# A change to a kernel

A Trainium2 kernel in raw Bass for eight cores. Each change is traced through the code before it is run; then its result is given, and at the end why.

## The inputs

From the reference program:

~~~python
kernel_name = 'mk_conv_preact_d2_conv_nchw96_61ad1a'
~~~

The reference program's inputs, by name, type and shape, before any split over the cores:

~~~text
x: float32 [2, 96, 96, 96]
L0_conv_W_in: float32 [96, 384]
L0_conv_b_in: float32 [384]
L0_conv_w_dw: float32 [192, 1, 3, 3]
L0_conv_b_dw: float32 [192]
L0_conv_A_log: float32 [768, 16]
L0_conv_Dp: float32 [768]
L0_conv_W_x: float32 [768, 38]
L0_conv_W_delta: float32 [6, 768]
L0_conv_b_delta: float32 [768]
L0_conv_ln_g: float32 [192]
L0_conv_ln_b: float32 [192]
L0_conv_W_out: float32 [192, 96]
L1_conv_xw: float32 [256, 96]
L1_conv_xb: float32 [256]
L1_conv_bcw: float32 [512, 96]
L1_conv_bcb: float32 [512]
L1_conv_dw: float32 [256, 96]
L1_conv_db: float32 [256]
L1_conv_yw: float32 [256, 256]
L1_conv_yb: float32 [256]
L1_conv_mw: float32 [256, 1024]
L1_conv_mb: float32 [256]
L1_conv_gw: float32 [256, 1024]
L1_conv_gb: float32 [256]
L1_conv_ow: float32 [96, 256]
L1_conv_ob: float32 [96]
~~~

## The kernel

This version passes the check below. Parts that the changes do not touch are left out, as marked.

~~~python
from contextlib import ExitStack
import concourse.bass as bass
from concourse import mybir
F32, F32R = mybir.dt.float32, mybir.dt.float32r
ALU = mybir.AluOpType
ACT = mybir.ActivationFunctionType
C, H, W = 96, 96, 96
L = H * W
D = 192
N = 16
EPS = 1e-5
BATCHES, CORES = 2, 8
QUARTERS = CORES // BATCHES
R4 = 4 * W
NR = L // R4
HH = H // 2
PW = W + 2
XR = 5
XB = (HH + 2) // XR
Z_EARLY = 3
SET_AT = {NR // 2 - 5: 0, NR // 2 - 2: 1}
T = 512
TB = T // 128
NCH = L // T
KT = 4 * D // 128
# ... lines 26 to 40 left out
SC_RING = 12
H_RING, DBU_RING = 3, 3
LAT = 256
NPASS = LAT // 128
NDIR = 4
DIRS = (0, 2, 1, 3)
SW = 2 * R4
NS = L // SW
HRING, CRING = 6, 2
LQ = L // QUARTERS
PIECES = 6
TM = LQ // PIECES
# ... lines 53 to 59 stand in the diff
    ctx = ExitStack()
    with ctx:
        def sb(name, shape):
            return ctx.enter_context(nc.sbuf_tensor(name, shape, F32))
        def sem(name):
            return ctx.enter_context(nc.semaphore(name))
# ... lines 66 to 72 left out
        mf_d = nc.dram_tensor("mf_d", [128, 8 * 2 * LAT], F32).ap()
        cst = sb("cst", [128, K_END])
# ... lines 75 to 79 left out
        one = cst[:, K_ONE:K_ONE + 1]
        picked = ctx.enter_context(nc.sbuf_tensor("picked", [128, 2 * NDIR * PIECES], mybir.dt.uint32))
        wz = sb("wz", [C, D])
        wzs = sb("wzs", [C, D])
        bzs = sb("bzs", [128, 2])
        taps = sb("taps", [128, 2, 9])
        vec = sb("vec", [128, 8])
        wx = sb("wx", [128, 2, 3, XC])
        wdl = sb("wdl", [97, KT * 128])
        aneg = sb("aneg", [128, N * KT])
        dps = sb("dps", [128, 2, 4])
        dsum = sb("dsum", [128, 2])
# ... lines 92 to 96 left out
        gn = sb("gn", [C, 8])
        b1t = sb("b1t", [128, 8])
        b1s = sb("b1s", [128, 8])
        nb1 = sb("nb1", [128, 2])
        zero = sb("zero", [128, 1])
        ybt = sb("ybt", [128, 2])
        bmt = sb("bmt", [128, 4])
# ... lines 104 to 109 stand in the diff
            out_ = []
            for n in sizes:
                out_.append(arena[:, at:at + n])
                at += n
            assert at <= ARENA, at
            return out_
        def part_at(name, at, shape):
            return nc.alloc_sbuf_tensor_at(name, shape, F32R, offset=arena_at + 4 * at).ap()
        (xr,) = lay(0, [L])
        xr = xr[0:C, :]
        p_xp, p_wa, p_wi, p_x2, p_ac, p_us, p_z = lay(L, [PW * PW, 9 * 128, D, 2 * (HH + 2) * PW, 2 * HH * W, 2 * R4, 4 * T])
        p_wa = p_wa[0:C + 1, :].rearrange("p (t d) -> p t d", t=9)
        p_xp = p_xp[0:C + 1, :].rearrange("p (h w) -> p h w", w=PW)
        p_wi = p_wi[0:C + 1, :]
        p_x2 = p_x2.rearrange("p (s h w) -> p s h w", s=2, w=PW)
# ... lines 125 to 137 stand in the diff
        taps_hi, taps_lo = (part_at(f"taps_{i}", at_taps + i * 9 * 128, [C + 1, 9, 128]) for i in range(2))
        assert at_taps + 2 * 9 * 128 <= ARENA
        (dt, du, dbu, h, bb, ab, uu, ee, ww, ll, xd, ys, sc) = lay(0, [
# ... lines 141 to 154 left out
        o_sq = o_sq.rearrange("p (q j t) -> p q j t", q=2, j=2)
        o_n = o_n.rearrange("p (q j t) -> p q j t", q=N_RING, j=2)
        o_g, o_z = (v.rearrange("p (q j t) -> p q j t", q=q, j=2) for v, q in ((o_g, G_RING), (o_z, LATE_RING)))
# ... lines 158 to 168 stand in the diff
        m_w = m_w.rearrange("p (k m) -> p k m", k=8)
        w_hi, w_lo = (part_at(f"w_{i}", at_first + (1 + i) * WEIGHTS, [128, 8, 2 * LAT]) for i in range(2))
        late = lay(0, [PIECE] * (PIECES + 2 * YRING - 4))
        *x_early, y_early = (v.rearrange("p (k t) -> p k t", k=NDIR) for v in early)
        late = [v.rearrange("p (k t) -> p k t", k=NDIR) for v in late]
# ... lines 174 to 183 left out
        c_hi, c_lo = (part_at(f"c_{i}", at_first + 2 * PIECE + i * LAT, [C, LAT]) for i in range(2))
        assert 2 * PIECE + 2 * LAT <= WEIGHTS
        bank = [ctx.enter_context(nc.psum_tensor(f"bank{i}", [128, T], F32)) for i in range(8)]
        P, DA, Y, MIX = bank[0:2], bank[2:4], bank[4:7], bank[7]
        WB = bank[6:8]
# ... lines 189 to 200 stand in the diff
        stats_mean = sem("stats_mean")
        group_psum = sem("group_psum")
        group_spread = sem("group_spread")
        group_deviation = sem("group_deviation")
        z_weights = sem("z_weights")
# ... lines 206 to 210 left out
        conv_weights_in = sem("conv_weights_in")
        conv_weights_ready = sem("conv_weights_ready")
        pads_zeroed = sem("pads_zeroed")
        edge_in = sem("edge_in")
        padded_ready = sem("padded_ready")
# ... lines 216 to 227 left out
        A_exped = sem("A_exped")
# ... lines 229 to 274 left out
        l1_psum = sem("l1_psum")
        l1_gate = sem("l1_gate")
        l1_bgate = sem("l1_bgate")
        l1_v = sem("l1_v")
# ... lines 279 to 306 left out
        def wait(eng, semaphore, count):
            if count > 0:
                eng.wait_ge(semaphore, count)
# ... lines 310 to 337 left out
        scans += [(1, d, s) for s in range(NS) for d in range(1, NDIR)]
        turn_of = {scan: n for n, scan in enumerate(scans)}
        first_half = turn_of[0, NDIR - 1, NS - 1] + 1
        copies = [scan for scan in scans if scan[1] >= 2]
        copy_of = {scan: n for n, scan in enumerate(copies)}
# ... lines 343 to 348 stand in the diff
            for turn in range(NCH + LAST_LAG):
                for lag, stage in stages:
                    if 0 <= turn - lag < NCH:
                        stage(turn - lag)
        LOADS = 18
# ... lines 354 to 373 stand in the diff
                    base = (2 * way + g) * D
                    loads.append((wx[:, g, 2 * way, :], wxp[base:base + 128, :]))
                    loads.append((wx[64 * way:64 * way + 64, g, 1, :], wxp[base + 128:base + D, :]))
# ... lines 377 to 386 stand in the diff
                sp.dma_start(z_d[0:128, at], p_z[:, c % 2, 0, :]).then_inc(z_stored[c % 2], 16)
                sp.dma_start(z_d[128:D, at], p_z[0:64, c % 2, 1, :]).then_inc(z_stored[c % 2], 16)
            def store_set(set_):
                if set_ == 0:
                    sp.wait_ge(sets_silu, 2)
                    for half in range(2):
                        sp.dma_start(u_d[128:D, half * HH * W:(half + 1) * HH * W],
                                     p_ac[64 * half:64 * half + 64, 0, :, :].rearrange("p h w -> p (h w)")) \
                            .then_inc(sets_stored, 16)
                else:
                    for half in range(2):
                        sp.wait_ge(sets_silu, 3 + half)
# ... lines 399 to 406 stand in the diff
                for q in range(2):
                    r = r2 * 2 + q
                    for c in z_with(r):
                        store_z(c)
                    sp.wait_ge(silu_done, r + 1)
# ... lines 412 to 418 stand in the diff
            for q in range(2):
                sp.wait_ge(z_stored[q], 32 * NCH // 2)
            barrier(sp, 0)
            def load_u(m):
# ... lines 423 to 425 left out
                for to, of in ((u[:, 0, :], u_d[0:128, fwd]), (u[0:64, 1, :], u_d[128:D, fwd]),
                               (u[:, 2, :], u_d[0:128, bwd]), (u[64:128, 3, :], u_d[128:D, bwd])):
                    sp.dma_start(to, of).then_inc(u_in[m % 2], 16)
# ... lines 429 to 431 left out
            def store_y(c):
# ... lines 433 to 436 left out
                sp.dma_start(yf_d[128:D, at], ys[0:64, 2, :]).then_inc(y_stored, 16)
                sp.dma_start(yb_d[128:D, at], ys[64:128, 2, :]).then_inc(y_stored, 16)
# ... lines 439 to 456 left out
            def load_sums(c):
                at, q = bass.ds(post[c] * T, T), in_slot(c)
                wait(sp, post_sum, 2 * (c - IN_RING + 1))
                if post[c] in (0, NCH - 1):
                    sp.wait_ge(y_stored, 64 * NCH)
                back = bass.ds(L - T - post[c] * T, T)
                for i, (of, where) in enumerate(((u_d, at), (yf_d, at), (yb_d, back))):
                    sp.dma_start(o_in[:, q, i, 0, :], of[0:128, where]).then_inc(post_in[q], 16)
                    sp.dma_start(o_in[0:64, q, i, 1, :], of[128:D, where]).then_inc(post_in[q], 16)
            sp.wait_ge(y_stored, 64 * (NCH - 1))
            sp.wait_ge(du_ready, KT * NCH)
            sp.wait_ge(xdbl_psum, NCH)
# ... lines 469 to 474 left out
            def load_late(c):
                at, late = bass.ds(post[c] * T, T), c % LATE_RING
                wait(sp, post_gated, 2 * (c - LATE_RING + 1))
                sp.dma_start(o_z[:, late, 0, :], z_d[0:128, at]).then_inc(post_z_in[late], 16)
                sp.dma_start(o_z[0:64, late, 1, :], z_d[128:D, at]).then_inc(post_z_in[late], 16)
                sp.dma_start(xr[:, at], x[0, :, at]).then_inc(post_z_in[late], 16)
# ... lines 481 to 493 stand in the diff
                sp.wait_ge(l1_stored[q], len(scans) // HRING * 16)
            barrier(sp, 3)
# ... lines 496 to 501 left out
        def _(pool):
            pool.memset(p_xp, 0.0).then_inc(pads_zeroed, 1)
            pool.wait_ge(taps_high, 1)
            pool.tensor_tensor(taps_lo, p_wa, taps_hi.bitcast(F32), ALU.subtract).then_inc(taps_split, 1)
# ... lines 506 to 511 left out
            def times_u(m, i):
                pool.wait_ge(dt_ready, KT * m + i + 1)
                wait(pool, dBu_ready, N * (m - 1))
                pool.tensor_tensor(du[:, m % 2, i, :], dt[:, m % 2, i, :], u_of(m, i), ALU.mult).then_inc(du_ready, 1)
# ... lines 516 to 555 left out
            def gather(to, rows, column, arrived):
                numbers = bass.IndirectOffsetOnAxis(ap=picked[0:to.shape[0], column:column + 1], axis=0)
                pool.indirect_dma_start(to, None, rows, numbers).then_inc(arrived, 16)
            def gather_states(ct, s):
                wait(pool, y_split, 2 * NDIR * (s - YRING + 1))
# ... lines 561 to 563 left out
            for q in range(HRING):
                pool.wait_ge(l1_stored[q], 16 * len(range(q, first_half, HRING)))
                wait(pool, x1_columns_stored[q % 2], 16 * (NR // 2))
# ... lines 567 to 574 left out
            for s in range(1, PIECES):
                gather_first_half(s)
                gather_states(1, s)
# ... lines 578 to 586 stand in the diff
            def group_std(i):
                act.wait_ge(group_psum, 2 * i + 2)
# ... lines 589 to 594 stand in the diff
                for j, n_ in halves:
                    act.activation(p_z[0:n_, c % 2, j, :], ZP[c % 2][j][0:n_, :], ACT.Silu, bias=bzs[0:n_, j:j + 1]) \
                        .then_inc(z_silu, 1)
            def silu_set(set_):
                for half in range(2):
# ... lines 600 to 620 stand in the diff
                    if r2 * 2 + q + 1 < NR // 2:
                        high_rows(r2 * 2 + q + 1)
                    for c in z_with(r2 * 2 + q):
                        silu_z(c)
                    wait(act, u_stored[q], 16 * r2)
                    act.wait_ge(conv_psum, r2 * 2 + q + 1)
                    act.activation(p_us[:, q, :], bank[q][:, 0:R4], ACT.Silu, bias=vec[:, 6:7]).then_inc(silu_done, 1)
# ... lines 628 to 630 left out
            def copy_xdbl(m):
# ... lines 632 to 634 left out
                act.copy(xd[0:XC, :], MIX[0:XC, :]).then_inc(xdbl_copied, 1)
            def reverse_rest(m):
                act.wait_ge(u_in[m % 2], 64 * (m // 2 + 1))
                act.copy(uu[64:128, m % 2, 1, :], uu[64:128, m % 2, 3, ::-1]).then_inc(u_reversed, 1)
            def copy_c(m):
# ... lines 640 to 642 left out
                act.copy(cct[:, m % 3, :, :], turned).then_inc(C_turned, 1)
# ... lines 644 to 713 left out
            def one_over_deviation(c):
                act.wait_ge(post_var, c + 1)
                wait(act, post_norm, 2 * (c - 1))
                act.activation(o_rs[:, c % 2, :], bank[2 + c % 2][:, :], ACT.Ln, bias=eps).then_inc(post_ln, 1)
                act.wait_ge(post_ln, c + 1)
                act.activation(o_rs[:, c % 2, :], o_rs[:, c % 2, :], ACT.Exp, scale=-0.5).then_inc(post_rstd, 1)
            def scale_norm(c):
                wait(act, post_out, c - N_RING + 1)
                for j, n_ in halves:
                    act.wait_ge(post_norm, 2 * c + j + 1)
                    act.activation(o_n[0:n_, c % N_RING, j, :], o_g[0:n_, c % G_RING, j, :], ACT.Identity,
                                   bias=vec[0:n_, 4 + j:5 + j], scale=vec[0:n_, 2 + j:3 + j]).then_inc(post_scaled, 1)
# ... lines 726 to 731 left out
            def gates(ct, r):
                i, at = ct * NR + r, slice(r * R4, (r + 1) * R4)
                psum = bank[i % 2 * 3]
                act.wait_ge(l1_psum, 3 * i + 1)
                act.activation(l_a[ct][:, at], psum[:, 0:R4], ACT.Sigmoid, bias=nb1[:, ct:ct + 1], scale=-1.0)
                wait(act, l1_bgate, i - 1)
                act.activation(l_sg[:, i % 2, :], psum[:, 0:R4], ACT.Sigmoid, bias=b1s[:, ct:ct + 1]).then_inc(l1_gate, 1)
            def copy_columns(ct, d, s):
                n = copy_of[ct, d, s]
                act.wait_ge(l1_v, (ct + 1) * NR)
                act.wait_ge(l1_gate, (ct + 1) * NR)
                if n >= CRING:
# ... lines 744 to 759 stand in the diff
            act.wait_ge(merge_weights_in, 16)
            for i in range(2 * NDIR):
                act.copy(w_hi[:, i, :], m_w[:, i, :]).then_inc(weight_high, 1)
            act.wait_ge(weight_split, 2 * NDIR)
            act.copy(c_hi, c_weights).then_inc(c_weight_high, 1)
            def high_x(m):
                act.wait_ge(merge_x1_in[m], 16 * NDIR)
                wait(act, merge_c_psum, 2 * NDIR * m)
                act.copy(x_hi, m_x[m]).then_inc(x1_high, 1)
            high_x(0)
            barrier(act, 3)
            def high_part(m):
                wait(act, merge_psum, 4 * (m - 1))
                for n, (ct, k) in enumerate(parts):
                    act.wait_ge(merge_y, 2 * NDIR * m + n + 1)
                    act.copy(y_hi[m % 2][:, n, :], m_y[ct][m % YRING][:, k, :]).then_inc(y_high, 1)
            high_part(0)
            for m in range(PIECES):
# ... lines 778 to 780 left out
                for j in range(2):
                    act.wait_ge(merge_psum, 4 * m + 2 * j + 1)
                    wait(act, merge_prod, 2 * (m - 1) + j + 1)
                    act.activation(m_g[:, j, :], bank[2 * j][:, 0:TM], ACT.Sigmoid, bias=bmf[:, 2 + j:3 + j]) \
                        .then_inc(merge_gate, 1)
# ... lines 786 to 802 stand in the diff
                dve.bn_aggr(mv[:, :], bnst[:, :]).then_inc(stats_mean, 1)
                dve.wait_ge(group_psum, 2 * i + 1)
                dve.tensor_copy(gn[:, 0:1], WB[0][0:C, 0:1])
                dve.drain()
                dve.tensor_tensor(gn[:, 1:2], mv[:, 0:1], gn[:, 0:1], ALU.subtract)
                dve.drain()
# ... lines 809 to 811 left out
                dve.reciprocal(gn[:, 3:4], gn[:, 5:6])
                dve.drain()
                dve.scalar_tensor_tensor(gn[:, 4:5], gn[:, 0:1], -1.0, gn[:, 3:4], ALU.mult, ALU.mult)
                dve.drain()
# ... lines 816 to 841 stand in the diff
                    for half in range(2):
                        r0, n_ = half * HH // 2, HH // 2
                        rows = p_ac[:, set_, r0:r0 + n_, :]
                        moved = p_x2[:, set_, r0 + tap // 3:r0 + tap // 3 + n_, tap % 3:tap % 3 + W]
                        if tap == 0:
                            dve.tensor_scalar(rows, moved, taps[:, set_, 0:1], None, ALU.mult).then_inc(tap_added, 1)
                        else:
# ... lines 849 to 854 stand in the diff
            dve.memset(carry[:, :, :], 0.0).then_inc(carry_zeroed, 1)
            dve.wait_ge(carry_zeroed, 1)
# ... lines 857 to 864 left out
            def scan(g, k):
# ... lines 866 to 871 left out
                dve.tensor_tensor_scan(h[:, g % H_RING, k, :], DA[k % 2][:, :], dbu[:, g % DBU_RING, k, :], carry[:, n, k:k + 1],
                                       ALU.mult, ALU.add).then_inc(scanned, 1)
# ... lines 874 to 916 left out
            def inputs(ct, r):
# ... lines 918 to 925 left out
                dve.scalar_tensor_tensor(l_v[ct][:, at], x_psum[:, 0:R4], b1s[:, 2 + ct:3 + ct],
                                         l_t[:, i % 2, :], ALU.add, ALU.mult).then_inc(l1_v, 1)
            def scan(ct, d, s):
                n, at = turn_of[ct, d, s], slice(s * SW, (s + 1) * SW)
                before = turn_of[ct, d, s - 1] if s else None
                wait(dve, l1_stored[n % HRING], 16 * (n // HRING))
                wait(dve, l1_scanned, max(n - 1, before + 1 if s else 0))
                start = l_h[:, before % HRING, SW - 1:SW] if s else zero[:, :]
                if d < 2:
                    dve.wait_ge(l1_v, ct * NR + 2 * (s + 1) if d == 0 else (ct + 1) * NR)
# ... lines 936 to 940 left out
                dve.tensor_tensor_scan(l_h[:, n % HRING, :], a, v, start, ALU.mult, ALU.add).then_inc(l1_scanned, 1)
# ... lines 942 to 946 left out
            dve.wait_ge(x1_columns_copied, NR)
# ... lines 948 to 952 left out
                scan(1, 0, s)
                scan(0, 3, s)
# ... lines 955 to 960 stand in the diff
                    .then_inc(weight_split, 1)
            dve.wait_ge(c_weight_high, 1)
            dve.tensor_tensor(c_lo, c_weights, c_hi.bitcast(F32), ALU.subtract).then_inc(c_weight_split, 1)
            def low_x(m):
                dve.wait_ge(x1_high, m + 1)
                wait(dve, merge_c_psum, 2 * NDIR * m)
# ... lines 967 to 969 left out
            def low_part(m, n):
                ct, k = parts[n]
                dve.wait_ge(y_high, 2 * NDIR * m + n + 1)
                dve.tensor_tensor(y_lo[m % 2][:, n, :], m_y[ct][m % YRING][:, k, :], y_hi[m % 2][:, n, :].bitcast(F32),
                                  ALU.subtract).then_inc(y_split, 1)
            def times_c(m):
                for n, (ct, k) in enumerate(parts):
                    y, use = m_y[ct][m % YRING][:, k, :], 2 * NDIR * m + n
                    dve.wait_ge(merge_in[ct][m], 16 * NDIR)
                    dve.wait_ge(merge_c_psum, use + 1)
                    dve.scalar_tensor_tensor(y, bank[5 + use % 3][:, 0:TM], b1s[:, 6 + ct:7 + ct], y,
                                             ALU.add, ALU.mult).then_inc(merge_y, 1)
# ... lines 982 to 985 left out
            def close(m):
                dve.wait_ge(merge_out_psum, m + 1)
                x_ = m_x[m][:, 0, :]
                dve.scalar_tensor_tensor(x_, bank[4][0:C, 0:TM], obt[:, 0:1], x_, ALU.add, ALU.add).then_inc(merge_out, 1)
            times_c(0)
            for m in range(PIECES):
# ... lines 992 to 996 left out
                for j in range(2):
                    dve.wait_ge(merge_gate, 2 * m + j + 1)
                    dve.wait_ge(merge_psum, 4 * m + 2 * j + 2)
                    dve.scalar_tensor_tensor(m_p[:, j, :], bank[2 * j + 1][:, 0:TM], bmf[:, j:j + 1], m_g[:, j, :],
                                             ALU.add, ALU.mult).then_inc(merge_prod, 1)
            close(PIECES - 1)
# ... lines 1003 to 1028 stand in the diff
            pe.matmul(WB[1][0:64, 1:2], wz[:, 128:D], gn[:, 4:5], start=True, stop=True).then_inc(z_bias_psum, 1)
            def project_z(c):
                pe.wait_ge(z_bias, 1)
                wait(pe, z_silu, 2 * (c - 1))
# ... lines 1033 to 1044 stand in the diff
                if i < XB:
                    for half in range(2):
                        at = half * HH + row
                        mm = pe.matmul(bank[2 + i % 2][64 * half:64 * half + 64, 0:XR * PW], p_wi[:, 128:D],
                                       p_xp[:, at:at + XR, :].rearrange("p h w -> p (h w)"), start=True, stop=True)
                else:
# ... lines 1051 to 1058 stand in the diff
                    for c in z_with(r):
                        project_z(c)
                    wait(pe, silu_done, r - 1)
                    pe.wait_ge(rows_split, r + 1)
                    for tap in range(9):
                        hi, lo = taps_hi[:, tap, :], taps_lo[:, tap, :]
                        xh, xl = (v[q][:, tap // 3:tap // 3 + 4, tap % 3:tap % 3 + W] for v in (x_rows_hi, x_rows_lo))
                        for i, (w, x_) in enumerate(((hi, xh), (hi, xl), (lo, xh))):
                            mm = pe.matmul(bank[q][:, 0:R4], w, x_, start=(tap + i == 0), stop=(tap == 8 and i == 2))
                    mm.then_inc(conv_psum, 1)
            barrier(pe, 0)
            def xdbl(m):
# ... lines 1071 to 1075 left out
                pe.matmul(o, wx[:, 0, 2, :], u[:, 2, ::-1], start=False, stop=True).then_inc(xdbl_psum, 1)
            def turn_c(m):
                pe.wait_ge(xdbl_copied, m + 1)
                for b in range(TB):
                    mm = pe.transpose(MIX[:, b * C:(b + 1) * C], xd[0:C, b * 128:(b + 1) * 128], cst[0:C, K_ID:K_ID + C])
                mm.then_inc(C_turned_psum, 1)
# ... lines 1082 to 1092 left out
            def turn_h(g, b):
# ... lines 1094 to 1096 left out
                for k in range(KT):
                    to = P[b % 2][:, k // 2 * 128:(k // 2 + 1) * 128]
                    mm = turn(to, h[:, g % H_RING, k, at], k == 0)
                mm.then_inc(h_turned, 1)
            def add_block(g, b):
# ... lines 1102 to 1104 left out
                for pair in range(PAIRS):
                    if n == 0 and b == 0:
                        wait(pe, y_copied, PAIRS * (c - 1) + pair + 1 if c else 0)
                    mm = turn(Y[pair][:, b * 128:(b + 1) * 128], sc[:, use % SC_RING, pair * 128:(pair + 1) * 128],
# ... lines 1109 to 1135 left out
            def mean(c):
                pe.wait_ge(post_sum, 2 * (c + 1))
                wait(pe, post_centred, 2 * (c - 1))
                over_channels(bank[c % 2][:, :], ones, o_g[:, c % G_RING]).then_inc(post_mean, 1)
            def variance(c):
                pe.wait_ge(post_square, 2 * (c + 1))
                wait(pe, post_ln, c - 1)
                over_channels(bank[2 + c % 2][:, :], ones, o_sq[:, c % 2]).then_inc(post_var, 1)
            def project_out(c):
                pe.wait_ge(post_gated, 2 * (c + 1))
                wait(pe, x1_ready, c - 1)
                over_channels(bank[4 + c % 2][0:C, :], w_out, o_n[:, c % N_RING]).then_inc(post_out, 1)
            turns([(MEAN, mean), (VAR, variance), (OUT, project_out)])
            barrier(pe, 2)
            group_norm(1)
            pe.wait_ge(l1_weights_scaled, 1)
            def gate_bias():
# ... lines 1153 to 1163 stand in the diff
                        w = 2 * part + ct
                        pe.matmul(bank[i % 2 * 3 + j][:, 0:R4], l_w[:, w * 128:(w + 1) * 128],
                                  xr[:, r * R4:(r + 1) * R4], start=True, stop=True).then_inc(l1_psum, 1)
            barrier(pe, 3)
            pe.wait_ge(weight_split, 2 * NDIR)
            pe.wait_ge(c_weight_split, 1)
            def project_c(m, first, last):
                pe.wait_ge(x1_split, m + 1)
                for n in range(first, last):
# ... lines 1173 to 1177 left out
                    for i, (w, x_) in enumerate(((hi, xh), (hi, xl), (lo, xh))):
                        mm = pe.matmul(bank[5 + use % 3][:, 0:TM], w, x_, start=(i == 0), stop=(i == 2))
                    mm.then_inc(merge_c_psum, 1)
            def mix(m, j):
                wait(pe, merge_prod if j % 2 else merge_gate, 2 * (m - 1) + j // 2 + 1)
                col = (LAT if j % 2 == 0 else 0) + (j // 2) * 128
                for n, (ct, k) in enumerate(parts):
                    hi, lo = (w[:, 2 * k + ct, col:col + 128] for w in (w_hi, w_lo))
                    yh, yl = y_hi[m % 2][:, n, :], y_lo[m % 2][:, n, :]
                    if j == 0:
                        pe.wait_ge(y_split, 2 * NDIR * m + n + 1)
                    for i, (w, y) in enumerate(((hi, yh), (hi, yl), (lo, yh))):
                        mm = pe.matmul(bank[j][:, 0:TM], w, y, start=(n + i == 0), stop=(n == 2 * NDIR - 1 and i == 2))
                mm.then_inc(merge_psum, 1)
            def project(m):
                pe.wait_ge(merge_prod, 2 * m + 2)
                wait(pe, merge_out, m)
                for j in range(2):
                    mm = pe.matmul(bank[4][0:C, 0:TM], owt[:, j, :], m_p[:, j, :], start=(j == 0), stop=(j == 1))
                mm.then_inc(merge_out_psum, 1)
# ... lines 1198 to 1208 left out
def kernel(**inputs):
# ... lines 1210 to 1222 left out
    wx = v["L0_conv_W_x"]
# ... lines 1224 to 1227 left out
    const = np.zeros((128, K_END), f)
# ... lines 1229 to 1236 left out
    inner = np.zeros((PW, PW), f)
# ... lines 1238 to 1244 left out
    wdw = v["L0_conv_w_dw"].reshape(D, 9)
# ... lines 1246 to 1249 left out
        "v192": np.concatenate([tiles(a, 2) for a in (bz, v["L0_conv_ln_g"], v["L0_conv_ln_b"])] + [bdw], 1),
# ... lines 1251 to 1258 left out
        "yb": tiles(v["L1_conv_yb"], 2),
# ... lines 1260 to 1285 left out
~~~

## The check

Each version is built for the chip and then run in the instruction-level simulator with its race detector on. The run must end, and the outputs must be finite and agree with the reference within bounds. A version can fail by a data race, a semaphore race, a deadlock, NaN or inf, wrong values, a read of memory that it has not written, or a refusal by the build. The simulator fills memory that was never written with NaN and refuses most reads of bytes that still belong to an earlier tile. The race detector takes semaphore waits and drains, with what follows from them, as order. Queue order serves between TensorE's matmuls and transposes, except in the row-tile case below; on another engine it does not order a compute instruction's write after an earlier compute instruction's read, whatever the distance. It also counts as data races, when nothing orders them, two engines on one PSUM bank and 32-partition quadrant, reads included; two matmuls from different row tiles of one tiling mode into one bank and quadrant; and two Pool instructions in which different Q7 cores both read or both write the same 16 partitions, the cores being counted from each operand's start partition. A wait on an engine's compute instruction covers its earlier compute instructions. Most reads of SBUF or PSUM bytes last written under another tensor's name are refused, padding included.

## Change 1, to the kernel above

~~~diff
--- before.py
+++ after.py
@@ -53,7 +53,9 @@
 YRING = 3
 K_ID, K_REV, K_GM, K_MEAN, K_EPS, K_ONE = 0, 128, 256, 256 + C, 384 + C, 385 + C
 K_END = K_ONE + 1
-ARENA = 48000
+ARENA = 48896
+IMAGE_PIECES = 6
+FOLD_AT = 5
 ENGINES = 5
 def vmamba_then_s6(nc, x, win, wdw, wdv, v192, wxp, alog, dp, wdel, wout, w1, b1, yw, yb, wt, bm, ow, ob, const, inner,
                    pick, out):
@@ -104,6 +106,7 @@
         bmf = sb("bmf", [128, 4])
         owt = sb("owt", [128, 2, C])
         obt = sb("obt", [C, 1])
+        l_yw = sb("l_yw", [128, 2, LAT])
         arena = sb("arena", [128, ARENA])
         arena_at = nc.sbuf_base - 4 * ARENA
         def lay(at, sizes):
@@ -125,13 +128,8 @@
         p_ac = p_ac.rearrange("p (s h w) -> p s h w", s=2, w=W)
         p_us = p_us.rearrange("p (q t) -> p q t", q=2)
         p_z = p_z.rearrange("p (q j t) -> p q j t", q=2, j=2)
-        p_wt, p_yw = lay(L + PW * PW + 9 * 128 + D, [8 * 512, 2 * LAT])
-        (p_mf,) = lay(ARENA - 8 * 512, [8 * 512])
-        p_wb = p_us.rearrange("p q t -> p (q t)")[:, 0:512]
-        p_wt, p_mf = (v.rearrange("p (k m) -> p k m", k=8) for v in (p_wt, p_mf))
-        p_yw = p_yw.rearrange("p (k m) -> p k m", k=2)
         step = 6 * PW + 4
-        at_rows = ARENA - 8 * 512 - 1904
+        at_rows = 42000
         at_taps = at_rows + 4 * step
         x_rows_hi = [part_at(f"x_rows_hi_{q}", at_rows + q * step, [C + 1, 6, PW]) for q in range(2)]
         x_rows_lo = [part_at(f"x_rows_lo_{q}", at_rows + (2 + q) * step, [C + 1, 6, PW]) for q in range(2)]
@@ -158,11 +156,13 @@
         second, l_0 = lay(0, [2 * L, 2 * L])
         l_av = [v.rearrange("p (i l) -> p i l", i=2) for v in (l_0, second)]
         l_a, l_v = (l_av[0][:, 0, :], l_av[1][:, 1, :]), (l_av[0][:, 1, :], l_av[1][:, 0, :])
-        l_w, l_sg, l_t, l_h, l_cp, l_x = lay(4 * L, [8 * 128, 2 * R4, 2 * R4, HRING * SW, CRING * 2 * SW, 2 * R4])
+        l_w, l_sg, l_t, l_h, l_cp, l_x, l_wt = lay(
+            4 * L, [8 * 128, 2 * R4, 2 * R4, HRING * SW, CRING * 2 * SW, 2 * R4, 2 * 2 * LAT])
         l_sg, l_t, l_x = (v.rearrange("p (q t) -> p q t", q=2) for v in (l_sg, l_t, l_x))
         l_h = l_h.rearrange("p (q t) -> p q t", q=HRING)
         l_cp = l_cp.rearrange("p (q i t) -> p q i t", q=CRING, i=2)
         l_w, l_x = l_w[0:C, :], l_x[0:C]
+        l_wt = l_wt.rearrange("p (k m) -> p k m", k=2)
         PIECE, WEIGHTS = NDIR * TM, 8 * 2 * LAT
         at_first, at_tail = 2 * L, 4 * L + 8 * 128
         m_w, _, _, *early = lay(at_first, [WEIGHTS] * 3 + [PIECE] * 4)
@@ -189,12 +189,12 @@
         ZP = (bank[4:6], bank[6:8])
         phase_done = sem("phase_done")
         weights_in = sem("weights_in")
-        merge_parts_in = [sem(f"merge_parts_in_{half}") for half in range(2)]
+        yw_in = sem("yw_in")
+        merge_part_in = sem("merge_part_in")
         norm_weights_in = sem("norm_weights_in")
-        image_in = [sem(f"image_in_{half}") for half in range(2)]
+        image_in = [sem(f"image_in_{i}") for i in range(IMAGE_PIECES)]
         merge_weight_psum = sem("merge_weight_psum")
         merge_weight_copied = sem("merge_weight_copied")
-        merge_bias_step = sem("merge_bias_step")
         merge_bias_psum = sem("merge_bias_psum")
         merge_bias = sem("merge_bias")
         merge_weight_stored = sem("merge_weight_stored")
@@ -343,6 +343,10 @@
         parts = [(ct, k) for ct in range(NPASS) for k in range(NDIR)]
         halves = ((0, 128), (1, 64))
         post = [*range(1, NCH - 1), 0, NCH - 1]
+        def fold_round(d):
+            return 1 + FOLD_AT * d
+        def fold_turn(d):
+            return NS + 4 * (fold_round(d) // 2) + 9
         def in_slot(c):
             return IN_RING - 1 - c % IN_RING
         def turns(stages):
@@ -354,20 +358,15 @@
         block = ctx.enter_context(nc.Block())
         @block.sync
         def _(sp):
-            sp.dma_start(ybt[:, :], yb).then_inc(merge_parts_in[0], 16)
-            sp.dma_start(p_yw, yw.rearrange("(k p) m -> p k m", p=128)).then_inc(merge_parts_in[0], 16)
-            for half, arrived in enumerate(merge_parts_in):
-                part = wt[half * 2 * LAT:(half + 1) * 2 * LAT, :]
-                sp.dma_start(p_wt[:, 4 * half:4 * half + 4, :], part.rearrange("(k p) m -> p k m", p=128)).then_inc(arrived, 16)
-            for half, arrived in enumerate(image_in):
-                at = bass.ds(half * L // 2, L // 2)
+            for i, arrived in enumerate(image_in):
+                at = bass.ds(i * L // IMAGE_PIECES, L // IMAGE_PIECES)
                 sp.dma_start(xr[:, at], x[0, :, at]).then_inc(arrived, 16)
-            for to, of in ((cst[:, :], const), (aneg[:, :], alog), (vec[:, :], v192), (wz[:, :], win[0:C, D:2 * D])):
-                sp.dma_start(to, of).then_inc(norm_weights_in, 16)
+            sp.wait_ge(pads_zeroed, 1)
+            sp.dma_start(p_xp[C:C + 1, :, :], inner.rearrange("o (h w) -> o h w", w=PW)).then_inc(edge_in, 16)
             loads = [
                 (dps[:, :, :], dp), (wdl[:, :], wdel), (wo[0:128, 0, :], wout[0:128, :]), (wo[0:64, 1, :], wout[128:D, :]),
                 (b1t[:, :], b1), (bmt[:, :], bm), (owt[:, :, :], ow.rearrange("(k p) c -> p k c", p=128)),
-                (obt[:, :], ob), (taps[:, :, :], wdv), (picked[:, :], pick),
+                (obt[:, :], ob), (ybt[:, :], yb), (picked[:, :], pick),
             ]
             for g in range(2):
                 for way in range(2):
@@ -377,10 +376,6 @@
             assert len(loads) == LOADS
             for to, of in loads:
                 sp.dma_start(to, of).then_inc(weights_in, 16)
-            sp.dma_start(p_wa, wdw[:, 0:128].unsqueeze(0).broadcast_to([C + 1, 9, 128])).then_inc(conv_weights_in, 16)
-            sp.dma_start(p_wi, win[:, 0:D]).then_inc(conv_weights_in, 16)
-            sp.wait_ge(pads_zeroed, 1)
-            sp.dma_start(p_xp[C:C + 1, :, :], inner.rearrange("o (h w) -> o h w", w=PW)).then_inc(edge_in, 16)
             def store_z(c):
                 at = bass.ds(c * T, T)
                 sp.wait_ge(z_silu, 2 * (c + 1))
@@ -399,8 +394,6 @@
                         rows = slice(half * HH // 2, (half + 1) * HH // 2)
                         sp.dma_start(u_d[0:128, (HH + half * HH // 2) * W:(HH + (half + 1) * HH // 2) * W],
                                      p_ac[:, 1, rows, :].rearrange("p h w -> p (h w)")).then_inc(sets_stored, 16)
-            sp.wait_ge(merge_weight_copied, 8)
-            sp.dma_start(mf_d, p_mf.rearrange("p k m -> p (k m)")).then_inc(merge_weight_stored, 16)
             for c in range(Z_EARLY):
                 store_z(c)
             for r2 in range(NR // 4):
@@ -412,7 +405,6 @@
                     sp.dma_start(u_d[0:128, bass.ds(r * R4, R4)], p_us[:, q, :]).then_inc(u_stored[q], 16)
                     if r in SET_AT:
                         store_set(SET_AT[r])
-            sp.wait_ge(merge_weight_stored, 16)
             sp.wait_ge(sets_stored, 64)
             for q in range(2):
                 sp.wait_ge(u_stored[q], 16 * NR // 4)
@@ -481,13 +473,29 @@
             turns([(ADD, load_later_sums), (LATE, load_late)])
             sp.dma_start(l_w, w1).then_inc(l1_weights_in, 16)
             barrier(sp, 2)
+            def load_merge_part(d):
+                part = wt[d * LAT:(d + 1) * LAT, :].rearrange("(k p) m -> p k m", p=128)
+                wait(sp, merge_weight_stored, 16 * d)
+                sp.dma_start(l_wt, part).then_inc(merge_part_in, 16)
+            def store_merge_part(d):
+                sp.wait_ge(merge_weight_copied, 2 * (d + 1))
+                sp.dma_start(mf_d[:, 2 * d * 2 * LAT:(2 * d + 2) * 2 * LAT], l_wt.rearrange("p k m -> p (k m)")) \
+                    .then_inc(merge_weight_stored, 16)
             sp.dma_start(x1_d[0], xr).then_inc(x1_stored, 16)
+            sp.dma_start(l_yw[:, :, :], yw.rearrange("(k p) m -> p k m", p=128)).then_inc(yw_in, 16)
+            load_merge_part(0)
             for n, (ct, d, s) in enumerate(scans):
+                for part in range(NDIR):
+                    if n == fold_turn(part):
+                        store_merge_part(part)
+                    if n == fold_turn(part) + 2 and part + 1 < NDIR:
+                        load_merge_part(part + 1)
                 for r in range(2 * n, 2 * n + 2) if n < NS else ():
                     sp.wait_ge(x1_columns_copied, r + 1)
                     sp.dma_start(x1_d[1, :, r * R4:(r + 1) * R4], l_x[:, r % 2, :]).then_inc(x1_columns_stored[r % 2], 16)
                 sp.wait_ge(l1_scanned, n + 1)
                 if n + 1 == first_half:
+                    sp.wait_ge(merge_weight_stored, 16 * NDIR)
                     sp.dma_start(m_w.rearrange("p k m -> p (k m)"), mf_d).then_inc(merge_weights_in, 16)
                 sp.dma_start(h_d[ct][DIRS[d], :, s * SW:(s + 1) * SW], l_h[:, n % HRING, :]).then_inc(l1_stored[n % HRING], 16)
             for q in range(HRING):
@@ -578,9 +586,11 @@
             barrier(pool, 4)
         @block.scalar
         def _(act):
-            for i in range(8):
-                act.wait_ge(merge_weight_psum, i + 1)
-                act.copy(p_mf[:, i, :], bank[i % 4][:, :]).then_inc(merge_weight_copied, 1)
+            for to, of in ((cst[:, :], const), (vec[:, :], v192), (wz[:, :], win[0:C, D:2 * D]), (aneg[:, :], alog)):
+                act.dma_start(to, of).then_inc(norm_weights_in, 16)
+            act.dma_start(p_wi, win[:, 0:D]).then_inc(conv_weights_in, 16)
+            act.dma_start(taps[:, :, :], wdv).then_inc(conv_weights_in, 16)
+            act.dma_start(p_wa, wdw[:, 0:128].unsqueeze(0).broadcast_to([C + 1, 9, 128])).then_inc(conv_weights_in, 16)
             act.wait_ge(norm_weights_in, 64)
             act.activation(aneg[:, :], aneg[:, :], ACT.Exp).then_inc(A_exped, 1)
             act.preload_act_table(ACT.Sqrt)
@@ -589,6 +599,12 @@
                 act.activation(gn[:, 5:6], WB[0][0:C, 1:2], ACT.Sqrt, bias=eps[0:C, :]).then_inc(group_deviation, 1)
             group_std(0)
             act.preload_act_table(ACT.Silu)
+            act.wait_ge(z_weights, 1)
+            act.wait_ge(pads_zeroed, 1)
+            for i in range(IMAGE_PIECES // 2, IMAGE_PIECES):
+                act.wait_ge(image_in[i], 16)
+            act.activation(p_xp[0:C, HH + 1:H + 1, 1:W + 1], xr[:, HH * W:L].rearrange("c (h w) -> c h w", w=W), ACT.Identity,
+                           scale=gn[:, 3:4], bias=gn[:, 4:5]).then_inc(padded_ready, 1)
             def silu_z(c):
                 act.wait_ge(z_psum, c + 1)
                 wait(act, z_stored[c % 2], 32 * (c // 2))
@@ -600,21 +616,23 @@
                     act.wait_ge(tap_added, set_ * 18 + 17 + half)
                     rows = p_ac[:, set_, half * HH // 2:(half + 1) * HH // 2, :]
                     act.activation(rows, rows, ACT.Silu, bias=vec[:, 7 - set_:8 - set_]).then_inc(sets_silu, 1)
-            for c in range(Z_EARLY):
-                silu_z(c)
             def high_rows(r):
                 wait(act, conv_psum, r - 1)
                 act.copy(x_rows_hi[r % 2], conv_rows(r)).then_inc(rows_high, 1)
-            act.wait_ge(merge_bias_psum, 1)
-            for i in range(2 * XB):
+            def copy_projection(i):
                 act.wait_ge(projection_psum, i + 1)
                 act.copy(p_x2[:, i // XB, i % XB * XR:(i % XB + 1) * XR, :],
                          bank[2 + i % 2][:, 0:XR * PW].rearrange("p (h w) -> p h w", w=PW)).then_inc(projection_copied, 1)
+            for i in range(XB):
+                copy_projection(i)
+            for c in range(Z_EARLY):
+                silu_z(c)
             act.wait_ge(conv_weights_ready, 1)
-            act.wait_ge(merge_weight_stored, 16)
             act.copy(taps_hi, p_wa).then_inc(taps_high, 1)
+            for i in range(XB, 2 * XB):
+                copy_projection(i)
             act.wait_ge(edge_in, 16)
-            act.wait_ge(padded_ready, 1)
+            act.wait_ge(padded_ready, 2)
             high_rows(0)
             for r2 in range(NR // 4):
                 for q in range(2):
@@ -744,16 +762,24 @@
                     act.wait_ge(l1_scanned, turn_of[copies[n - CRING]] + 1)
                 act.copy(l_cp[:, n % CRING, :, :].rearrange("p i (w h) -> p i w h", h=H),
                          columns(l_av[ct], s, SW // H, d == 3)).then_inc(l1_columns_copied, 1)
+            def copy_merge_part(r):
+                for d in range(NDIR):
+                    if r == fold_round(d):
+                        for ct in range(NPASS):
+                            act.wait_ge(merge_weight_psum, d + 1)
+                            act.copy(l_wt[:, ct, :], bank[6 + ct][:, :]).then_inc(merge_weight_copied, 1)
             for r in range(NR):
                 gates(0, r)
             gates(1, 0)
             gates(1, 1)
+            copy_merge_part(1)
             for s in range(NS):
                 copy_columns(0, 2, s)
                 copy_columns(0, 3, s)
                 for r in range(2 * s + 2, 2 * s + 4):
                     if r < NR:
                         gates(1, r)
+                        copy_merge_part(r)
             for s in range(NS):
                 for d in (2, 3):
                     copy_columns(1, d, s)
@@ -786,17 +812,9 @@
             barrier(act, 4)
         @block.vector
         def _(dve):
-            dve.wait_ge(merge_parts_in[0], 48)
-            dve.tensor_scalar(p_wb, p_wt[:, 0, :], ybt[:, 0:1], None, ALU.mult).then_inc(merge_bias_step, 1)
-            for k in range(1, 8):
-                dve.wait_ge(merge_bias_step, k)
-                if k == 4:
-                    dve.wait_ge(merge_parts_in[1], 16)
-                dve.scalar_tensor_tensor(p_wb, p_wt[:, k, :], ybt[:, k % 2:k % 2 + 1], p_wb, ALU.mult, ALU.add) \
-                    .then_inc(merge_bias_step, 1)
-            for half in range(2):
-                dve.wait_ge(image_in[half], 16)
-                for c in range(half * NCH // 2, (half + 1) * NCH // 2):
+            for i in range(IMAGE_PIECES):
+                dve.wait_ge(image_in[i], 16)
+                for c in range(i * NCH // IMAGE_PIECES, (i + 1) * NCH // IMAGE_PIECES):
                     dve.bn_stats(bnst[:, 6 * c:6 * c + 6], xr[:, c * T:(c + 1) * T])
             def group_norm(i):
                 dve.drain()
@@ -816,26 +834,16 @@
             dve.wait_ge(norm_weights_in, 64)
             group_norm(0)
             dve.tensor_scalar(wzs[:, :], wz[:, :], gn[:, 3:4], None, ALU.mult).then_inc(z_weights, 1)
+            dve.wait_ge(pads_zeroed, 1)
+            dve.tensor_scalar(p_xp[0:C, 1:HH + 1, 1:W + 1], xr[:, 0:HH * W].rearrange("c (h w) -> c h w", w=W), gn[:, 3:4],
+                              gn[:, 4:5], ALU.mult, ALU.add).then_inc(padded_ready, 1)
             dve.wait_ge(z_bias_psum, 1)
             dve.tensor_tensor(bzs[:, 0:1], WB[1][:, 0:1], vec[:, 0:1], ALU.add)
             dve.tensor_tensor(bzs[0:64, 1:2], WB[1][0:64, 1:2], vec[0:64, 1:2], ALU.add)
             dve.drain().then_inc(z_bias, 1)
-            dve.wait_ge(conv_weights_in, 32)
+            dve.wait_ge(conv_weights_in, 48)
             dve.tensor_tensor(p_wa, p_wa, p_wi[:, 0:128].unsqueeze(1).broadcast_to([C + 1, 9, 128]), ALU.mult) \
                 .then_inc(conv_weights_ready, 1)
-            dve.wait_ge(pads_zeroed, 1)
-            dve.tensor_scalar(p_xp[0:C, 1:H + 1, 1:W + 1], xr.rearrange("c (h w) -> c h w", w=W), gn[:, 3:4],
-                              gn[:, 4:5], ALU.mult, ALU.add).then_inc(padded_ready, 1)
-            dve.wait_ge(weights_in, 16 * LOADS)
-            dve.tensor_tensor(wx[:, 0, :, :], wx[:, 0, :, :], wx[:, 1, :, :], ALU.add)
-            dve.tensor_scalar(wdl[:, :], wdl[:, :], 0.5, None, ALU.mult)
-            dve.tensor_tensor(dps[:, :, 0:2], dps[:, :, 0:2], dps[:, :, 2:4], ALU.add)
-            dve.drain()
-            dve.tensor_tensor(dsum[:, :], dps[:, :, 0], dps[:, :, 1], ALU.add)
-            dve.wait_ge(merge_bias_psum, 1)
-            dve.tensor_tensor(bmf[:, :], bank[0][:, 0:4], bmt[:, :], ALU.add).then_inc(merge_bias, 1)
-            dve.wait_ge(A_exped, 1)
-            dve.tensor_scalar(aneg[:, :], aneg[:, :], -1.0, None, ALU.mult)
             for set_ in range(2):
                 dve.wait_ge(projection_copied, XB * (set_ + 1))
                 for tap in range(9):
@@ -849,6 +857,15 @@
                             dve.wait_ge(tap_added, set_ * 18 + (tap - 1) * 2 + half + 1)
                             dve.scalar_tensor_tensor(rows, moved, taps[:, set_, tap:tap + 1], rows, ALU.mult, ALU.add) \
                                 .then_inc(tap_added, 1)
+                if set_ == 0:
+                    dve.wait_ge(weights_in, 16 * LOADS)
+                    dve.tensor_tensor(wx[:, 0, :, :], wx[:, 0, :, :], wx[:, 1, :, :], ALU.add)
+                    dve.tensor_scalar(wdl[:, :], wdl[:, :], 0.5, None, ALU.mult)
+                    dve.tensor_tensor(dps[:, :, 0:2], dps[:, :, 0:2], dps[:, :, 2:4], ALU.add)
+                    dve.drain()
+                    dve.tensor_tensor(dsum[:, :], dps[:, :, 0], dps[:, :, 1], ALU.add)
+                    dve.wait_ge(A_exped, 1)
+                    dve.tensor_scalar(aneg[:, :], aneg[:, :], -1.0, None, ALU.mult)
             barrier(dve, 0)
             dve.memset(xd[64:96, :], 0.0)
             dve.memset(xd[96:97, :], 1.0)
@@ -955,6 +972,11 @@
             for s in range(NS):
                 for d in range(1, NDIR):
                     scan(1, d, s)
+            dve.wait_ge(merge_bias_psum, NDIR)
+            for d in range(NDIR):
+                wait(dve, merge_bias, d)
+                dve.tensor_tensor(bmf[:, :], bank[5][:, R4 + 4 * d:R4 + 4 * d + 4], bmf[:, :] if d else bmt[:, :], ALU.add) \
+                    .then_inc(merge_bias, 1)
             for i in range(2 * NDIR):
                 dve.wait_ge(weight_high, i + 1)
                 dve.tensor_tensor(w_lo[:, i, :], m_w[:, i, :], w_hi[:, i, :].bitcast(F32), ALU.subtract) \
@@ -1003,26 +1025,12 @@
             barrier(dve, 4)
         @block.tensor
         def _(pe):
-            for d in range(NDIR):
-                if d % 2 == 0:
-                    pe.wait_ge(merge_parts_in[d // 2], 16 if d else 48)
-                for ct in range(NPASS):
-                    wait(pe, merge_weight_copied, 2 * d + ct - 3)
-                    for j in range(2):
-                        mm = pe.matmul(bank[(2 * d + ct) % 4][:, :], p_yw[:, j, ct * 128:ct * 128 + 128], p_wt[:, 2 * d + j, :],
-                                       start=(j == 0), stop=(j == 1))
-                    mm.then_inc(merge_weight_psum, 1)
             def group_norm(i):
                 pe.wait_ge(stats_mean, i + 1)
                 pe.matmul(WB[0][0:C, 0:1], gmask, mv[:, 0:1], start=True, stop=True).then_inc(group_psum, 1)
                 pe.wait_ge(group_spread, i + 1)
                 pe.matmul(WB[0][0:C, 1:2], gmask, gn[:, 2:3], start=True, stop=True).then_inc(group_psum, 1)
             pe.wait_ge(norm_weights_in, 64)
-            pe.wait_ge(merge_bias_step, 8)
-            pe.wait_ge(merge_weight_copied, 8)
-            for i in range(4):
-                mm = pe.matmul(bank[0][:, i:i + 1], p_wb[:, i * 128:(i + 1) * 128], one, start=True, stop=True)
-            mm.then_inc(merge_bias_psum, 1)
             group_norm(0)
             pe.wait_ge(z_weights, 1)
             pe.matmul(WB[1][:, 0:1], wz[:, 0:128], gn[:, 4:5], start=True, stop=True)
@@ -1033,12 +1041,7 @@
                 at = slice(c * T, (c + 1) * T)
                 pe.matmul(ZP[c % 2][0][:, :], wzs[:, 0:128], xr[:, at], start=True, stop=True)
                 pe.matmul(ZP[c % 2][1][0:64, :], wzs[:, 128:D], xr[:, at], start=True, stop=True).then_inc(z_psum, 1)
-            for c in range(Z_EARLY):
-                project_z(c)
-            pe.wait_ge(conv_weights_ready, 1)
-            pe.wait_ge(edge_in, 16)
-            pe.wait_ge(padded_ready, 1)
-            for i in range(2 * XB):
+            def project(i):
                 if i >= 2:
                     pe.wait_ge(projection_copied, i - 1)
                 row = i % XB * XR
@@ -1051,8 +1054,16 @@
                     mm = pe.matmul(bank[2 + i % 2][:, 0:XR * PW], p_wi[:, 0:128],
                                    p_xp[:, HH + row:HH + row + XR, :].rearrange("p h w -> p (h w)"), start=True, stop=True)
                 mm.then_inc(projection_psum, 1)
+            pe.wait_ge(conv_weights_in, 48)
+            pe.wait_ge(edge_in, 16)
+            pe.wait_ge(padded_ready, 2)
+            for i in range(XB):
+                project(i)
+            for c in range(Z_EARLY):
+                project_z(c)
+            for i in range(XB, 2 * XB):
+                project(i)
             pe.wait_ge(taps_split, 1)
-            pe.wait_ge(merge_bias, 1)
             for r2 in range(NR // 4):
                 for q in range(2):
                     r = r2 * 2 + q
@@ -1153,11 +1164,28 @@
                 for j in range(8):
                     mm = pe.matmul(WB[1][:, j:j + 1], l_w[:, j * 128:(j + 1) * 128], gn[:, 0:1], start=True, stop=True)
                 mm.then_inc(l1_bias_psum, 1)
+            def fold_merge_part(d):
+                pe.wait_ge(yw_in, 16)
+                pe.wait_ge(merge_part_in, 16 * (d + 1))
+                wait(pe, merge_weight_copied, 2 * d)
+                for i in range(4):
+                    for j in range(2):
+                        mm = pe.matmul(bank[5][:, R4 + 4 * d + i:R4 + 4 * d + i + 1], l_wt[:, j, i * 128:(i + 1) * 128],
+                                       ybt[:, j:j + 1], start=(j == 0), stop=(j == 1))
+                mm.then_inc(merge_bias_psum, 1)
+                for ct in range(NPASS):
+                    for j in range(2):
+                        mm = pe.matmul(bank[6 + ct][:, :], l_yw[:, j, ct * 128:ct * 128 + 128], l_wt[:, j, :],
+                                       start=(j == 0), stop=(j == 1))
+                mm.then_inc(merge_weight_psum, 1)
             for ct in range(NPASS):
                 for r in range(NR):
                     i = ct * NR + r
                     if i == 2:
                         gate_bias()
+                    for d in range(NDIR):
+                        if ct == 1 and r == fold_round(d):
+                            fold_merge_part(d)
                     wait(pe, l1_gate, i - 1)
                     wait(pe, l1_v, i - 1)
                     for j, part in enumerate((0, 2, 1)):
~~~

### Trace

**Step 1. Hunks in order.**
- Constants: `ARENA` 48000→48896; `IMAGE_PIECES = 6`, `FOLD_AT = 5`.
- New `l_yw` [128,2,256]. `p_wt`, `p_yw`, `p_mf`, `p_wb` are removed; `at_rows = 42000`.
- New `l_wt` in the arena, [128,2,512].
- Semaphores: `merge_parts_in` and `merge_bias_step` go; `yw_in` and `merge_part_in` arrive; six `image_in`.
- `fold_round`, `fold_turn` are added.
- SP: image in six pieces, edge early, `ybt` in `loads` instead of `taps`; fold loads and stores move among the scan turns.
- ACT: issues norm and convolution weight DMAs, pads half the image, copies projections in two runs, runs `copy_merge_part`.
- DVE: pads the other half, weight preparation moves after set 0, bias sum before `weight_split`.
- PE: the fold moves to the gate loop of ct 1; `project(i)` splits around `project_z`.

**Step 2. Arena layout.** With L = 9216 the first-phase list ends at 9216+9604+1152+192+9800+9216+768+2048 = 41996. `at_rows` was 48000−4096−1904 = 42000, so it is unchanged. Each step is 592, so `at_taps` is 44368 and the taps end at 46672. For `l_wt`, 4L + 1024+768+768+4608+3072+768 = 47872, and adding 1024 gives 48896, exactly `ARENA`. The assert in `lay` holds. The full SBUF sum needs tensors in left-out lines. The printed growth is 3584+2048 bytes; a total cannot be formed.

**Step 3. Counts on the moved loads.** `loads` holds ten plus eight entries, so `LOADS = 18` stands. `norm_weights_in` gets four DMAs, 64, and every printed wait asks for 64. `conv_weights_in` gets `p_wi`, `taps`, `p_wa`, and both waits ask for 48. Each wait needs the full total, which is what the Trainium skill's DMA page requires before data counts as landed. `ybt` is covered by DVE's `weights_in` wait before barrier 0.

**Step 4. Is the padded image whole and ordered?** DVE writes rows 1..48 from `xr` 0..4607. ACT writes rows 49..96 from 4608..9215 after `image_in[3..5]`. ACT's `gn[:, 3:4]` and `gn[:, 4:5]` are covered by `act.wait_ge(z_weights, 1)`. Both waited on `pads_zeroed`. The edge DMA writes partition 96 only. The printed PE and ACT waits ask for `padded_ready` 2, both increments. Whether Pool's left-out lines wait on it is not shown.

**Step 5. Can the first phase stall?** XB = 10. PE's `project(0)`..`project(9)` feed ACT's first ten copies, each two banks apart. PE then does z 0..2 while ACT runs `silu_z(0..2)`; z 2 needs `z_silu` 2, which `silu_z(0)` gives. `project(10)` needs `projection_copied` 9 and `project(12)` needs 11, given after `taps_hi`. DVE gives `conv_weights_ready` without needing a projection. No cycle. The second `def project(m)` rebinds the name only after these calls.

**Step 6. Fold data.** `load_merge_part(d)` fills `l_wt`. PE multiplies it after `merge_part_in` reaches 16(d+1). ACT waits `merge_weight_psum` d+1, which follows all PE reads of that part, then overwrites `l_wt`. SP stores after `merge_weight_copied` 2(d+1), and the next load waits for that store. The bytes are ordered. In the final bias loop `wait(dve, merge_bias, d)` orders each in-place addition.

**Step 7. Is bank 5 free when the bias matmuls write it?** The writes are `bank[5][:, R4 + 4 * d + i:...]`, all 128 partitions. The gate loop writes `bank[i % 2 * 3 + j]`, so every odd i uses banks 3, 4, 5 with bank 5 at j = 2. NR = 24.

The fold call stands above `wait(pe, l1_gate, i - 1)` and `wait(pe, l1_v, i - 1)`. For d = 0, r = 1, i = 25. The last waits PE passed were those of i = 24: `l1_gate` ≥ 23 and `l1_v` ≥ 23. They cover i = 0..22. Round 23 is odd and its j = 2 product lies in bank 5. The printed ACT `gates` reads only j = 0, so the other two products belong to DVE's `inputs`, which finishes round 23 with `l1_v` 24. Its exact bank lines are left out, but no printed ACT reader takes them.

Could the fold's own waits close this? `yw_in` 16 and `merge_part_in` 16 come from DMAs issued at the start of the phase, and `merge_weight_copied` is waited at 0. None follows round 23. The wait for `l1_v` 24 comes only after the fold. DVE's read and PE's writes are therefore unordered on bank 5, all quadrants. Disjoint columns do not help: the Trainium skill's PSUM page has two engines on one bank × quadrant colliding at disjoint columns too.

**Step 8. Later folds on bank 5, and the cycle they may close.** `fold_turn(0)` = 12+0+9 = 21, so part 1 is loaded at n = 23, after `l1_scanned` 23. The formula and the adjacent `scan(1, 0, s)`, `scan(0, 3, s)` suggest four turns per s from turn 12; the full order is left out. Turn 22 would then be (1,0,2), which needs `l1_v` 24+6 = 30. Hence i = 29 is read before fold 1 at i = 30.

For part 2, `fold_turn(1)` = 33 and the load is at n = 35, after turn 34, (1,0,5) in that order. That scan waits `l1_v` 24+12 = 36, so it needs round i = 35. Fold 2 stands before round 35's matmuls (r = 11) and waits for that very load. PE, DVE and SP would wait on each other. For part 3, `fold_turn(2)` = 41, load at n = 43, after (1,0,7), rows up to 15, and the fold at row 16: open.

**Step 9. Other banks.** `merge_weight_psum` uses banks 6 and 7, outside the gate loop's 0..5. The next fold waits for ACT's copies by `wait(pe, merge_weight_copied, 2 * d)`.

**Step 10. Weighing.** Two faults stand. The bank 5 conflict arises at i = 25 from printed waits, on every schedule, since nothing orders the accesses. The cycle at i = 35 comes ten rounds later and leans on an inferred turn order. The forecast is a PSUM bank race at the first fold, with the deadlock as the runner-up.

Verdict before the run: it fails with a data race (chance of passing: 4 in 100).

### Result

The version failed with a data race.

~~~text
PsumBankConflict: PSUM bank conflict (core 0): DVE READ(bank5) and the earlier PE WRITE(bank5) both use PSUM bank 5, partitions 0-31, and nothing orders them: the earlier instruction is PE instruction #11520 and engine DVE is only synchronized with PE instructions through #11510.
Prior Instruction I-38198 :  PE Matmult out=[dt.float32@bank5_set+387:[[512, 128], [1, 1]]] in=[dt.float32@ybt_set:[[2, 128], [1, 1]], dt.float32@arena_set+48256:[[48896, 128], [1, 128]]] start_tensor_calc=True stop_tensor_calc=False tile_size=(128, 128) tile_position=(0, 0) 
Current Instruction I-21518 : DVE TensorScalarPtr wait:S[l1_psum]>=72 out=[dt.float32@arena_set+36480:[[48896, 128], [1, 384]]] in=[dt.float32@bank5_set:[[512, 128], [1, 384]], dt.float32@b1s_set+2:[[8, 128], [1, 1]], dt.float32@arena_set+39040:[[48896, 128], [1, 384]]] op0=AluOpType.add reverse0=False op1=AluOpType.mult reverse1=False apply_transpose=False is_tensor_scalar_addr=False is_scalar_tensor_tensor=True is_tensor_tensor_scan=False negate_second_output=False  update:S[l1_v]++1
~~~

## Trying a fix

Step 7 found it: `l1_psum` 72 marks round 23's DVE read, and bank 5 column 387 is `R4 + 3` of fold 0. The fold must follow `l1_v` ≥ 24. Step 8's likely cycle is mended through `FOLD_AT` 6, which also keeps every fold round odd.

~~~diff
--- before.py
+++ after.py
@@ -56,5 +56,5 @@
 ARENA = 48896
 IMAGE_PIECES = 6
-FOLD_AT = 5
+FOLD_AT = 6
 ENGINES = 5
 def vmamba_then_s6(nc, x, win, wdw, wdv, v192, wxp, alog, dp, wdel, wout, w1, b1, yw, yb, wt, bm, ow, ob, const, inner,
@@ -1184,9 +1184,9 @@
                     if i == 2:
                         gate_bias()
+                    wait(pe, l1_gate, i - 1)
+                    wait(pe, l1_v, i - 1)
                     for d in range(NDIR):
                         if ct == 1 and r == fold_round(d):
                             fold_merge_part(d)
-                    wait(pe, l1_gate, i - 1)
-                    wait(pe, l1_v, i - 1)
                     for j, part in enumerate((0, 2, 1)):
                         w = 2 * part + ct
~~~

Folds move to i = 25, 31, 37, 43. All are odd, so `l1_v` ≥ i - 1 covers the last earlier bank 5 read. Loads at turns 23, 35, 47 likely need rows through 5, 11, 17 only, before folds at rows 7, 13, 19. The last store, at turn 57, precedes the reload at 59. The risks are the left-out turn order and bias columns that must survive later starts in bank 5; both look sound. Chance of passing: 88 in 100.

The patched version passed the check.

The run confirms that the patched version passes the check (it was not run on a chip). The moved call cures the race: each fold, now in an odd round, follows the `l1_v` count for the last earlier read of bank 5. The folds now start after both gate-loop waits, and the later three come one to three rounds later. `FOLD_AT = 6` was not tested alone; the cycle it addresses rests on a guessed turn order in left-out lines.

## Why change 1 failed

The deciding rule, from the check and the Trainium skill's PSUM page, is per bank and quadrant; disjoint columns do not help. Before the change the fold ran in the first phase on banks 0 to 3, and the printed gate-loop matmuls wrote bank 5 only below `wait(pe, l1_v, i - 1)`.

A chip would be harmed if the accesses overlap: that page gives `PSUM_COLLISION` and wrong read data (not run).

The trace in hindsight. Step 7 decided it, and the message settles its left-out bank lines.

False: step 5, "each two banks apart"; `bank[2 + i % 2]` alternates banks 2 and 3, one apart.

Step 8's cycle rests on an inferred scan order, and no run showed it. Under that order the patched version does not have it: the load of part 2 still comes at n = 35 and still needs `l1_v` 36, which is rows through 11, but fold 2 now stands at row 13. Step 4's Pool wait remains on left-out lines.

To carry over. When matmuls are inserted into a loop that rotates PSUM banks, find the last access by another engine to the bank and quadrants they write, and check that a wait before their first write covers it, directly or through what follows from it; free columns there are no protection from another engine.
